# A change to a kernel

A Trainium2 kernel in raw Bass. Each change is traced through the code before it is run; then its result is given, and at the end why.

## The inputs

The reference program's inputs, by name, type and shape:

~~~text
x: float32 [64, 128, 128]
adj: float32 [64, 128, 128]
L0_gnn_widths: float32 [20]
L0_gnn_offsets: float32 [20]
L0_gnn_w_in2f: float32 [128, 128]
L0_gnn_fw1: float32 [20, 128]
L0_gnn_fb1: float32 [128]
L0_gnn_fw2: float32 [128, 128]
L0_gnn_fb2: float32 [128]
L0_gnn_ow1: float32 [128, 128]
L0_gnn_ob1: float32 [128]
L0_gnn_ow2: float32 [128, 128]
L0_gnn_ob2: float32 [128]
L1_gnn_W: float32 [128, 128]
L1_gnn_b: float32 [128]
~~~

## The kernel

This version passes the check below. Parts that the changes do not touch are left out, as marked.

~~~python
import math
from contextlib import ExitStack
import concourse.bass as bass
from concourse import mybir
F32 = mybir.dt.float32
BF16 = mybir.dt.bfloat16
U32 = mybir.dt.uint32
I32 = mybir.dt.int32
ALU = mybir.AluOpType
ACT = mybir.ActivationFunctionType
AX = mybir.AxisListType
B, N, C, R = 64, 128, 128, 20
PAIRS = B // 2
G = 2
TAB = 34
MAIN = 5
SLOTS = G * (MAIN + 1)
GROUPS, PER = SLOTS // 4, 4
RING = 3
UNROLL = 2 * RING
FIRST = 2 * C + 4 + R
PACKED = FIRST + 4 * C
CUTOFF = 5.0
LN2 = math.log(2.0)
CLAMP = 40.0
EPS = 1e-5
MAGIC = 1.5 * 2.0 ** 23
COS = [(-1.0) ** k * (math.pi / 10) ** (2 * k) / math.factorial(2 * k) for k in range(7)]
GRAPH_OF = [0, 0, 0, 0, 0, 0, 1, 1, 1, 1, 1, 1]
def build(nc, x, xT, adj, adjT, weights, biases, out):
    ctx = ExitStack()
    with ctx:
        def sb(name, shape, dt=F32):
            return ctx.enter_context(nc.sbuf_tensor(name, shape, dt))
        def pb(name, shape):
            return ctx.enter_context(nc.psum_tensor(name, shape, F32))
        def sem(name):
            return ctx.enter_context(nc.semaphore(name))
# ... lines 39 to 49 left out
        fw1s = packed[:, C:2 * C]
        FB1, OB1, width_c, noff_c = (packed[:, 2 * C + k:2 * C + k + 1] for k in range(4))
        fw1T = packed[:, 2 * C + 4:FIRST]
        fw2s, ow1s, ow2s, WTs = (packed[:, FIRST + k * C:FIRST + (k + 1) * C] for k in range(4))
# ... lines 54 to 67 left out
        ADJ = sb("ADJ", [N, UNROLL, G * N])
        XT = sb("XT", [C, RING, G * N])
        KEY = sb("KEY", [N, G, N])
        KEY2 = sb("KEY2", [N, G, N])
        IDX = sb("IDX", [N, G, 16], U32)
# ... lines 73 to 75 left out
        SEL = sb("SEL", [N, G, N])
# ... lines 77 to 80 left out
        SV = sb("SV", [N, RING, 2, SLOTS])
        RC = sb("RC", [N, RING, SLOTS])
        VB = sb("VB", [N, SLOTS, 32])
# ... lines 84 to 86 left out
        YT = sb("YT", [N, RING, 2 * G, C + TAB])
        M0 = sb("M0", [N, RING, G * N])
        YW0 = sb("YW0", [N, RING, G, C])
        SQ = sb("SQ", [N, GROUPS * N])
        FT = sb("FT", [N, RING, GROUPS * N])
        negs = sb("negs", [N, G * N])
        news = sb("news", [N, 8])
        flags = sb("flags", [N, 8])
        E = sb("E", [C, PER, GROUPS * N])
        S = sb("S", [C, RING, PER, GROUPS * N])
        P = sb("P", [N, GROUPS, PER * C])
        OH = sb("OH", [N, SLOTS, N])
        AGG = sb("AGG", [C, G * N])
        X = sb("X", [N, RING, G * C])
        XB = sb("XB", [N, RING, G * C])
        HM = sb("HM", [C, G * N])
        L2 = sb("L2", [C, G * N])
        S2 = sb("S2", [C, G * N])
        Z = sb("Z", [N, G * C])
        st = sb("st", [N, 2, G, 6])
# ... lines 107 to 111 left out
        ADN = sb("ADN", [N, RING, G * N])
# ... lines 113 to 116 left out
        U = sb("U", [N, G * C])
        V = sb("V", [N, G * C])
        Z2 = sb("Z2", [N, G * C])
        OUT = sb("OUT", [N, RING, G * C])
# ... lines 121 to 130 left out
        H = pb("H", [N, PER, 512])
        Wb = [pb(f"Wb{k}", [N, PER * C]) for k in range(2)]
        AG = pb("AG", [N, 512])
        M = pb("M", [N, 512])
        HH = H[:, :, 0:GROUPS * N]
        T1, T2, T3, T4 = (H[:, k, 0:G * N].rearrange("p (g c) -> p g c", g=G) for k in range(4))
        RANK = M[:, 504:506]
        GO = M[:, 0:G * (C + TAB)].rearrange("p (g c) -> p g c", g=G)
        def pair(t):
            return t.rearrange("p (g c) -> p g c", g=G)
        w_dma = sem("w_dma")
# ... lines 142 to 156 left out
        names = ("key_ready top8_ready key2_ready top16_ready over_ready idx_ready cnt_ready news_ready rank_mm rank_ready sela_ready sel_ready "
                 "y_mm y_ready gather_mm yo_ready rel_ready mask_ready picked_ready slots_ready vb_ready "
                 "m0_ready yw0_ready rc_ready bcast_mm sq_ready f_ready neg_ready h_mm hb_mm e_ready s_ready "
                 "agg_mm agg_ready ow1_mm e2_ready s2_ready ow2_mm xb_ready z_ready "
                 "x1_ready a2_mm ns_ready a2_ready out_mm rn_ready u_ready v_ready z2_ready out_ready "
                 "flags_ready st_ready mv_ready rs_ready shift_ready").split()
        s = {k: sem(k) for k in names}
# ... lines 164 to 175 left out
        gnames = ("rc y_mm y_ready pick bcast f h_mm hm l s w_mm p scat add agg "
                  "ow1_mm hm_ready l2_ready s2_ready ow2_mm z_ready xb_ready "
                  "x1_ready a2_mm ns_ready a2_ready out_mm rn_ready u_ready v_ready out_ready mv_ready rs_ready shift_ready").split()
        gs = {k: sem("g_" + k) for k in gnames}
        def wait(eng, which, value):
            if not isinstance(value, int) or value > 0:
                eng.wait_ge(which, value)
        block = ctx.enter_context(nc.Block())
        LAG = {"A": 0, "B1": 1, "B2": 2, "C1": 3, "N1": 4, "C2": 4, "N2": 5}
        AHEAD = 2
        def steps(eng, step, lag=LAG["N2"]):
            first = lag + 1
            rolls = (PAIRS - first) // UNROLL
            for t in range(first):
                step(t, t // UNROLL, t % UNROLL)
            with eng.Fori(0, rolls) as q:
                for k in range(UNROLL):
                    c = first + k
                    step(q * UNROLL + c, q + c // UNROLL, c % UNROLL)
            for t in range(first + UNROLL * rolls, PAIRS + lag):
                step(t, t // UNROLL, t % UNROLL)
        def on(t, stage):
            return not isinstance(t, int) or 0 <= t - LAG[stage] < PAIRS
        def w_bank(r, g):
            return (GROUPS * r + g) % 2
        def slot(r, lag=0):
            return (r - lag) % RING
        def turn(cyc, r, lag, ring=RING):
            return cyc * (UNROLL // ring) + (r - lag) // ring, (r - lag) % ring
        def load_a(sp, n, r):
            wait(sp, s["y_mm"], n - 2)
            sp.dma_start(XT[:, slot(r), :], xT[n]).then_inc(loadA[r], 16)
            wait(sp, s["key_ready"], n - 5)
            wait(sp, s["m0_ready"], n - 5)
            wait(sp, s["neg_ready"], n - 5)
            wait(sp, s["a2_mm"], n - 5)
            sp.dma_start(ADJ[:, r, :], adjT[n]).then_inc(loadA[r], 16)
        def load_x(sp, n, r):
            wait(sp, s["xb_ready"], n - 2)
            sp.dma_start(X[:, r, :], x[n]).then_inc(loadX[r], 16)
        def load_d(sp, n, r):
            wait(sp, s["ns_ready"], n - 2)
            sp.dma_start(ADN[:, r, :], adj[n]).then_inc(loadD[r], 16)
        @block.sync
        def _(sp):
# ... lines 221 to 225 left out
            def step(t, cyc, r):
                def has(lag):
                    return not isinstance(t, int) or 0 <= t - lag < PAIRS
                if has(0) and not (isinstance(t, int) and t == 0):
                    load_a(sp, t, r)
                if has(LAG["B2"]):
                    load_x(sp, t - LAG["B2"], slot(r, LAG["B2"]))
                if has(LAG["C2"]):
                    load_d(sp, t - LAG["C2"], slot(r, LAG["C2"]))
                lag = LAG["N2"] + AHEAD
                if has(lag):
                    rr = turn(cyc, r, lag)[1]
                    wait(sp, s["out_ready"], t - lag + 1)
                    sp.dma_start(out[t - lag], OUT[:, rr, :]).then_inc(stored[rr], 16)
            steps(sp, step, LAG["N2"] + AHEAD)
            for r in range(RING):
                sp.wait_ge(stored[r], 16 * ((PAIRS - r + RING - 1) // RING))
            sp.wait_ge(flag_ready, 1)
            general = sp.value_load(flag_i[0:1, 0:1], min_val=0, max_val=1)
            with sp.If(general > 0):
                with sp.Fori(0, PAIRS) as n:
                    sp.dma_start(ADJ[:, 0, :], adjT[n]).then_inc(g_load, 16)
                    sp.dma_start(ADN[:, 0, :], adj[n]).then_inc(g_load, 16)
# ... lines 249 to 255 left out
        POOL_HOT = range(7, 12)
        def one_hot(eng, q, idx, w):
            return eng.tensor_scalar(OH[:, q, :], iota[:], idx, w, ALU.is_equal, ALU.mult)
        @block.gpsimd
        def _(pool):
# ... lines 261 to 263 left out
            def step(t, cyc, r):
                if on(t, "B2"):
                    wait(pool, scat_mm[1], t - 2)
                    wait(pool, scat_mm[2], t - 2)
                    c, rr = turn(cyc, r, 2)
                    wait(pool, loadX[rr], c * 16 + 16)
                    wait(pool, s["z_ready"], t - 4)
                    nc.gpsimd.tensor_tensor(pair(XB[:, rr, :]), pair(X[:, rr, :]),
                                            ob2_bc.unsqueeze(1).broadcast_to([N, G, C]), ALU.add).then_inc(s["xb_ready"], 1)
                    for q in POOL_HOT:
                        last = one_hot(nc.gpsimd, q, SV[:, rr, 1, q:q + 1], RC[:, rr, q:q + 1])
                        if q % PER == PER - 1:
                            last.then_inc(oh_pool[q // PER], 1)
                if on(t, "C2"):
                    rr = slot(r, 4)
                    wait(pool, s["v_ready"], t - 3)
                    wait(pool, s["out_ready"], t - 4)
                    nc.gpsimd.tensor_tensor(Z2[:], V[:], X1[:, rr, :], ALU.add).then_inc(s["z2_ready"], 1)
                if on(t, "A"):
                    wait(pool, s["slots_ready"], t + 1)
                    val = SV[:, slot(r), 0, :]
                    nc.gpsimd.tensor_tensor(usq[:], val, val, ALU.mult)
                    nc.gpsimd.tensor_scalar(live[:], val, 0.0, None, ALU.is_gt)
                    nc.gpsimd.drain()
                    nc.gpsimd.tensor_scalar(acc[:], usq[:], COS[6], COS[5], ALU.mult, ALU.add)
                    for k in range(4, -1, -1):
                        nc.gpsimd.drain()
                        nc.gpsimd.tensor_tensor(acc[:], acc[:], usq[:], ALU.mult)
                        nc.gpsimd.drain()
                        nc.gpsimd.tensor_scalar(acc[:], acc[:], 1.0, COS[k], ALU.mult, ALU.add)
                    nc.gpsimd.drain()
                    nc.gpsimd.tensor_tensor(acc[:], acc[:], acc[:], ALU.mult)
                    nc.gpsimd.drain()
                    nc.gpsimd.tensor_tensor(RC[:, slot(r), :], acc[:], live[:], ALU.mult).then_inc(s["rc_ready"], 1)
                    if isinstance(t, int) and t == 0:
                        pool.wait_ge(v_setup, 1)
                    wait(pool, s["agg_mm"], t - 2)
                    wait(pool, s["y_ready"], t + 1)
                    nc.gpsimd.tensor_tensor(YW0[:, slot(r), :, :], YT[:, slot(r), 0:2 * G:2, 0:C],
                                            W0_bc[:].unsqueeze(1).broadcast_to([N, G, C]), ALU.mult).then_inc(s["yw0_ready"], 1)
                    nc.gpsimd.drain()
            steps(pool, step)
        def act_rstd(act, q, value, k0, k1):
            act.wait_ge(q["mv_ready"], value)
            nc.scalar.activation(lnv[:, k0:k1, :], mv[:, k0:k1, :, 1], ACT.Ln, bias=EPSC)
            nc.scalar.drain()
            nc.scalar.activation(rstd[:, k0:k1, :], lnv[:, k0:k1, :], ACT.Exp, scale=-0.5).then_inc(q["rs_ready"], 1)
        def act_norm(act, q, value, k, src, dst, done):
            act.wait_ge(q["shift_ready"], value)
            for g in range(G):
                last = nc.scalar.activation(dst[:, g * C:(g + 1) * C], src[:, g * C:(g + 1) * C], ACT.Identity,
                                            bias=shift[:, k, g:g + 1], scale=rstd[:, k, g:g + 1])
            last.then_inc(done, 1)
        def act_rowsum(act, q, n, rr):
            wait(act, q["rn_ready"], n)
            for g in range(G):
                last = nc.scalar.activation(scrap[:, g * N:(g + 1) * N], ADN[:, rr, g * N:(g + 1) * N], ACT.Identity, accum_out=ns[:, g:g + 1])
            last.then_inc(q["ns_ready"], 1)
        def act_a2(act, q, n):
            act.wait_ge(q["a2_mm"], n + 1)
            nc.scalar.copy(pair(A2[:]), T3).then_inc(q["a2_ready"], 1)
        @block.scalar
        def _(act):
            nc.scalar.preload_act_table_set("natural_log_exp_and_others")
            act.wait_ge(v_c0, 1)
            def w0_gauss():
                act.wait_ge(v_c1, 1)
                nc.scalar.activation(f0[:, 0:1], noff_c, ACT.Square)
                nc.scalar.drain()
                nc.scalar.activation(f0[:, 1:2], f0[:, 0:1], ACT.Exp, scale=coef_c).then_inc(a_c1, 1)
            def w0_soft():
                act.wait_ge(v_c2, 1)
                nc.scalar.activation(s0[:, 1:2], s0[:, 0:1], ACT.Exp)
                nc.scalar.drain()
                nc.scalar.activation(s0[:, 2:3], s0[:, 1:2], ACT.Ln, bias=0.5, scale=0.5).then_inc(a_c2, 1)
            def step(t, cyc, r):
                n1, n2 = on(t, "N1"), on(t, "N2")
                if on(t, "C1"):
                    act.wait_ge(s["agg_mm"], t - 2)
                    wait(act, s["ow1_mm"], t - 3)
                    nc.scalar.copy(AGG[:], AG[:, 0:G * N]).then_inc(s["agg_ready"], 1)
                if on(t, "A") or on(t, "C1"):
                    wait(act, s["flags_ready"], t)
                if on(t, "A"):
                    c, ra = turn(cyc, r, 0, UNROLL)
                    act.wait_ge(loadA[ra], c * 32 + 32)
                    nc.scalar.activation(negs[:], ADJ[:, ra, :], ACT.Relu, scale=-1.0,
                                         accum_out=news[:, 0:1]).then_inc(s["neg_ready"], 1)
                if on(t, "C2"):
                    c, rr = turn(cyc, r, 4)
                    act.wait_ge(loadD[rr], c * 16 + 16)
                    act_rowsum(act, s, t - 4, rr)
                if on(t, "A"):
                    act.wait_ge(s["y_mm"], t + 1)
                    wait(act, p_ready[2], t - 2)
                    nc.scalar.copy(YT[:, slot(r), 0:2 * G:2, 0:C], pair(M[:, 0:G * C])).then_inc(s["y_ready"], 1)
                if isinstance(t, int) and t == 0:
                    w0_gauss()
                    w0_soft()
                if n1 or n2:
                    act_rstd(act, s, t - 3, 0 if n1 else 1, 2 if n2 else 1)
                if on(t, "B1"):
                    act.wait_ge(s["h_mm"], t)
                    nc.scalar.activation(E[:, 0:2, :], HH[:, 0:2, :], ACT.Exp, bias=FB1)
                    act.wait_ge(s["hb_mm"], t)
                    nc.scalar.activation(E[:, 2:PER, :], HH[:, 2:PER, :], ACT.Exp, bias=FB1).then_inc(s["e_ready"], 1)
                if n1:
                    act_norm(act, s, t - 3, 0, Z, X1[:, slot(r, 4), :], s["x1_ready"])
                if n2:
                    c, rr = turn(cyc, r, 5)
                    if not isinstance(t, int) or t - 5 >= RING:
                        act.wait_ge(stored[rr], c * 16)
                    act_norm(act, s, t - 3, 1, Z2, OUT[:, rr, :], s["out_ready"])
                if on(t, "C1"):
                    act.wait_ge(s["ow1_mm"], t - 2)
                    nc.scalar.activation(pair(L2[:]), T1, ACT.Exp, bias=OB1, accum_out=news[:, 5:6]).then_inc(s["e2_ready"], 1)
                    wait(act, s["ow2_mm"], t - 3)
                    act.wait_ge(s["e2_ready"], t - 2)
                    nc.scalar.activation(S2[:], L2[:], ACT.Ln, bias=0.5, scale=0.5).then_inc(s["s2_ready"], 1)
                if on(t, "A"):
                    act.wait_ge(s["gather_mm"], t + 1)
                    nc.scalar.copy(YT[:, slot(r), 1:2 * G:2, :], GO).then_inc(s["yo_ready"], 1)
                if on(t, "C2"):
                    act_a2(act, s, t - 4)
                if on(t, "B1"):
                    act.wait_ge(s["e_ready"], t)
                    nc.scalar.activation(S[:, slot(r, 1), :, :], E[:], ACT.Ln, bias=0.5, scale=0.5).then_inc(s["s_ready"], 1)
                if on(t, "A"):
                    act.wait_ge(s["slots_ready"], t + 1)
                    wait(act, s["bcast_mm"], t)
                    nc.scalar.copy(VB[:], SV[:, slot(r), 0, :].unsqueeze(2).broadcast_to([N, SLOTS, 32])).then_inc(s["vb_ready"], 1)
                    act.wait_ge(s["bcast_mm"], t + 1)
                    nc.scalar.activation(SQ[:], M[:, 0:GROUPS * N], ACT.Square, bias=noff_c).then_inc(s["sq_ready"], 1)
                    nc.scalar.drain()
                    nc.scalar.activation(FT[:, slot(r), :], SQ[:], ACT.Exp, scale=coef_c).then_inc(s["f_ready"], 1)
            steps(act, step)
            act.wait_ge(flag_ready, 1)
            general = act.value_load(flag_i[0:1, 0:1], min_val=0, max_val=1)
            with act.If(general > 0):
                with act.Fori(0, PAIRS) as n:
                    act.wait_ge(g_load, n * 64 + 64)
                    for g in range(G):
                        act.wait_ge(gs["y_mm"], n * 2 + (g + 1))
                        nc.scalar.copy(YT[:, 0, 0, 0:C], M[:, 0:C]).then_inc(gs["y_ready"], 1)
                        with act.Fori(0, N // PER) as i:
                            m = n * (G * N // PER) + i + g * (N // PER)
                            act.wait_ge(gs["bcast"], m + 1)
                            nc.scalar.activation(SQ[:, 0:N], M[:, 0:N], ACT.Square, bias=noff_c)
                            nc.scalar.drain()
                            nc.scalar.activation(FT[:, 0, 0:N], SQ[:, 0:N], ACT.Exp, scale=coef_c).then_inc(gs["f"], 1)
                            act.wait_ge(gs["hm"], m + 1)
                            nc.scalar.activation(E[:, :, 0:N], E[:, :, 0:N], ACT.Exp)
                            nc.scalar.drain()
                            nc.scalar.activation(E[:, :, 0:N], E[:, :, 0:N], ACT.Ln, bias=0.5, scale=0.5).then_inc(gs["l"], 1)
                    act.wait_ge(gs["hm_ready"], n + 1)
                    nc.scalar.activation(L2[:], HM[:], ACT.Exp)
                    nc.scalar.drain()
                    nc.scalar.activation(L2[:], L2[:], ACT.Ln, bias=0.5, scale=0.5).then_inc(gs["l2_ready"], 1)
                    act_rstd(act, gs, n * 2 + 1, 0, 1)
                    act_norm(act, gs, n * 2 + 1, 0, Z, X1[:, 0, :], gs["x1_ready"])
                    act_rowsum(act, gs, n, 0)
                    act_a2(act, gs, n)
                    act_rstd(act, gs, n * 2 + 2, 1, 2)
                    act_norm(act, gs, n * 2 + 2, 1, Z2, OUT[:, 0, :], gs["out_ready"])
                act.nop()
        def v_residual(v, q, n, rr):
            v.wait_ge(q["ow2_mm"], n + 1)
            v.wait_ge(q["xb_ready"], n + 1)
            nc.vector.tensor_tensor(pair(Z[:]), T2, pair(XB[:, rr, :]), ALU.add).then_inc(q["z_ready"], 1)
        def v_stats(src, k):
            for g in range(G):
                last = nc.vector.bn_stats(st[:, k, g, :], src[:, g * C:(g + 1) * C])
            return last
        def v_moments(k):
            for g in range(G):
                last = nc.vector.bn_aggr(mv[:, k, g, :], st[:, k, g, :])
            return last
        def v_shift(v, q, value, k0, k1):
            v.wait_ge(q["rs_ready"], value)
            nc.vector.scalar_tensor_tensor(shift[:, k0:k1, :], mv[:, k0:k1, :, 0], -1.0, rstd[:, k0:k1, :],
                                           ALU.mult, ALU.mult).then_inc(q["shift_ready"], 1)
        def v_rn(v, q, n):
            v.wait_ge(q["ns_ready"], n + 1)
            nc.vector.reciprocal(rn[:], ns[:]).then_inc(q["rn_ready"], 1)
        def v_scale(v, q, n):
            v.wait_ge(q["rn_ready"], n + 1)
            v.wait_ge(q["out_mm"], n + 1)
            for g in range(G):
                last = nc.vector.scalar_tensor_tensor(U[:, g * C:(g + 1) * C], T4[:, g, :], rn[:, g:g + 1], bL_bc,
                                                      ALU.mult, ALU.add)
            last.then_inc(q["u_ready"], 1)
        def v_leaky(v, q, n):
            v.wait_ge(q["u_ready"], n + 1)
            nc.vector.scalar_tensor_tensor(V[:], U[:], 0.01, U[:], ALU.mult, ALU.max).then_inc(q["v_ready"], 1)
        @block.vector
        def _(v):
            nc.vector.memset(ones[:], 1.0)
            nc.vector.memset(ones_h[:], 1.0)
            nc.vector.memset(flags[:], 0.0)
            nc.vector.memset(news[:], 0.0)
            nc.vector.memset(YT[:, :, :, C + TAB - 1:C + TAB], 0.0)
            nc.vector.memset(EPSC, EPS)
            v.wait_ge(pool_consts, 2)
# ... lines 467 to 473 left out
            def columns():
                v.wait_ge(w_dma, 16)
                nc.vector.tensor_scalar(noff_c, noff_c, -1.0, None, ALU.mult)
                nc.vector.tensor_tensor(coef_c, width_c, width_c, ALU.mult)
                nc.vector.tensor_scalar(FB1L, FB1, LN2, None, ALU.subtract)
                nc.vector.tensor_scalar(OB1L, OB1, LN2, None, ALU.subtract)
                nc.vector.drain()
                nc.vector.reciprocal(coef_c, coef_c)
                nc.vector.drain()
                nc.vector.tensor_scalar(coef_c, coef_c, -0.5, None, ALU.mult).then_inc(v_c1, 1)
            def w0_hidden():
                v.wait_ge(pe_c1, 1)
                nc.vector.tensor_scalar(s0[:, 0:1], AG[:, 0:1], FB1, CLAMP, ALU.add, ALU.min).then_inc(v_c2, 1)
            def w0_columns():
                v.wait_ge(a_c2, 1)
                nc.vector.scalar_tensor_tensor(s0[:, 3:4], AG[:, 0:1], FB1L, s0[:, 2:3], ALU.add, ALU.max)
                nc.vector.drain()
                nc.vector.tensor_scalar(S2[:, 0:N], ones[:], s0[:, 3:4], None, ALU.mult).then_inc(v_c2, 1)
            def w0_rows():
                v.wait_ge(c_dma, 32)
                v.wait_ge(pe_c2, 1)
                nc.vector.tensor_tensor(W0_bc[:], AG[:, 0:C], b2_bc, ALU.add)
                nc.vector.drain().then_inc(v_setup, 1)
# ... lines 497 to 505 left out
                nc.vector.tensor_copy(b2_mid[:], b2_res[:])
                nc.vector.drain()
                nc.vector.tensor_tensor(b2_res[:], b2_res[:], b2_mid[:], ALU.subtract)
                nc.vector.tensor_scalar(b2_sel[:], b2_hi[:], ident[:, 0:1], None, ALU.mult)
                nc.vector.drain()
                nc.vector.scalar_tensor_tensor(b2_sel[:], b2_mid[:], ident[:, 1:2], b2_sel[:], ALU.mult, ALU.add)
                nc.vector.drain()
                nc.vector.scalar_tensor_tensor(b2_sel[:], b2_res[:], ident[:, 2:3], b2_sel[:], ALU.mult, ALU.add)
                nc.vector.drain()
                for t in range(PER):
                    last = nc.vector.tensor_copy(b2_rows[:, t, :], b2_sel[:])
                last.then_inc(v_setup, 1)
            def times_y(t, r, rr, g):
                v.wait_ge(w_mm[g], t - 1)
                wait(v, scat_mm[g], t - 2)
                y = YT[:, rr, :, 0:C]
                if g != 1:
                    y = YT[:, rr, g, 0:C].unsqueeze(1).broadcast_to([N, PER, C])
                nc.vector.tensor_tensor(P[:, g, :].rearrange("p (t c) -> p t c", t=PER),
                                        Wb[w_bank(r, g)][:].rearrange("p (t c) -> p t c", t=PER), y, ALU.mult).then_inc(p_ready[g], 1)
            def hot(rr, q):
                last = one_hot(nc.vector, q, SV[:, rr, 1, q:q + 1], RC[:, rr, q:q + 1])
                if q % PER == PER - 1 or q + 1 in POOL_HOT:
                    last.then_inc(oh_ready[q // PER], 1)
            def step(t, cyc, r):
                a, b2, c1, n1, c2, n2 = (on(t, k) for k in ("A", "B2", "C1", "N1", "C2", "N2"))
                ra, rb = slot(r), slot(r, 2)
                tab = YT[:, ra, 0:2 * G:2, C:C + TAB]
                ovt = YT[:, ra, 1:2 * G:2, C:C + TAB]
                c, rd = turn(cyc, r, 0, UNROLL)
                if a:
                    v.wait_ge(loadA[rd], c * 32 + 32)
                    nc.vector.scalar_tensor_tensor(KEY[:], pair(ADJ[:, rd, :]), CUTOFF, pair(ADJ[:, rd, :]),
                                                   ALU.is_lt, ALU.mult).then_inc(s["key_ready"], 1)
                if n1:
                    v.wait_ge(s["z_ready"], t - 3)
                    last = v_stats(Z, 0)
                if n2:
                    v.wait_ge(s["z2_ready"], t - 4)
                    last = v_stats(Z2, 1)
                if n1 or n2:
                    last.then_inc(s["st_ready"], 1)
                if a:
                    v.wait_ge(s["key_ready"], t + 1)
                    wait(v, s["agg_mm"], t - 2)
                    nc.vector.tensor_scalar(M0[:, ra, :], ADJ[:, rd, :], 0.0, None, ALU.is_equal).then_inc(s["m0_ready"], 1)
                    for g in range(G):
                        last = nc.vector.max(tab[:, g, 0:8], KEY[:, g, :])
                    last.then_inc(s["top8_ready"], 1)
                if isinstance(t, int) and t == 0:
                    columns()
                if b2:
                    v.wait_ge(s["rc_ready"], t - 1)
# ... lines 559 to 567 left out
                if a:
# ... lines 569 to 571 left out
                    for g in range(G):
                        nc.vector.max_index(IDX[:, g, 0:8], tab[:, g, 0:8], KEY[:, g, :])
                if isinstance(t, int) and t == 0:
                    w0_hidden()
                if n1:
                    last = v_moments(0)
                if n2:
                    last = v_moments(1)
                if n1 or n2:
                    last.then_inc(s["mv_ready"], 1)
                if b2:
                    if a:
                        v.wait_ge(s["key2_ready"], t + 1)
                    hot(rb, 2)
                elif a:
                    nc.vector.drain()
                if a:
                    for g in range(G):
                        last = nc.vector.max(tab[:, g, 8:16], KEY2[:, g, :])
                    last.then_inc(s["top16_ready"], 1)
                if b2:
                    hot(rb, 3)
                    times_y(t, r, rb, 0)
                if a:
                    v.wait_ge(s["top16_ready"], t + 1)
                    nc.vector.tensor_scalar(over[:], tab[:, :, MAIN:16], 0.0, None, ALU.is_gt).then_inc(s["over_ready"], 1)
                if n1 or n2:
                    v_shift(v, s, t - 3, 0 if n1 else 1, 2 if n2 else 1)
                if a:
                    v.wait_ge(s["over_ready"], t + 1)
                    with nc.allow_low_precision(reason="whole numbers up to 11"):
                        nc.vector.tensor_reduce(cnt[:, ra, :], over[:], AX.X, ALU.add).then_inc(s["cnt_ready"], 1)
                if isinstance(t, int) and t == 1:
                    w0_rows()
                if a:
                    for g in range(G):
                        last = nc.vector.max_index(IDX[:, g, 8:16], tab[:, g, 8:16], KEY2[:, g, :])
                    last.then_inc(s["idx_ready"], 1)
                    nc.vector.tensor_copy(news[:, 1:3], tab[:, :, 15])
                if b2:
                    times_y(t, r, rb, 1)
                if a:
                    v.wait_ge(s["idx_ready"], t + 1)
                    nc.vector.tensor_copy(tab[:, :, 16:32], IDX[:])
                    v.wait_ge(s["rank_mm"], t + 1)
                    nc.vector.tensor_copy(tab[:, :, 32], RANK).then_inc(s["rank_ready"], 1)
                if b2:
                    wait(v, scat_mm[1], t - 2)
                    hot(rb, 4)
                if a:
                    v.wait_ge(s["rank_ready"], t + 1)
                    nc.vector.tensor_tensor(end[:], tab[:, :, 32], cnt[:, ra, :], ALU.add)
                    for g in range(G):
                        last = nc.vector.tensor_scalar(SELa[:, g, :], iota[:], tab[:, g, 32:33], None, ALU.is_ge)
                    last.then_inc(s["sela_ready"], 1)
                if b2:
                    hot(rb, 5)
                if a:
                    v.wait_ge(s["sela_ready"], t + 1)
                    wait(v, s["gather_mm"], t)
                    for g in range(G):
                        last = nc.vector.scalar_tensor_tensor(SEL[:, g, :], iota[:], end[:, g:g + 1], SELa[:, g, :],
                                                              ALU.is_lt, ALU.mult)
                    last.then_inc(s["sel_ready"], 1)
                    nc.vector.tensor_scalar(news[:, 3:5], end[:], float(N), None, ALU.subtract).then_inc(s["news_ready"], 1)
                if isinstance(t, int) and t == 0:
                    w0_columns()
                if isinstance(t, int) and t == 1:
                    bias_rows()
                if b2:
                    hot(rb, 6)
                    times_y(t, r, rb, 2)
                if a:
                    v.wait_ge(s["yo_ready"], t + 1)
                    nc.vector.tensor_scalar(rel[:], ovt[:, :, 32], part5[:, 0:1], -1.0, ALU.subtract, ALU.mult).then_inc(s["rel_ready"], 1)
                    for g, q in ((0, 0), (1, 8)):
                        nc.vector.tensor_copy(SV[:, ra, :, q:q + 4],
                                              tab[:, g, 0:32].rearrange("p (k c) -> p k c", k=2)[:, :, 0:4])
                    nc.vector.tensor_copy(SV[:, ra, :, 4:8:2],
                                          tab[:, :, 0:32].rearrange("p g (k c) -> p k g c", k=2)[:, :, :, 4])
                if a:
                    v.wait_ge(s["rel_ready"], t + 1)
                    nc.vector.tensor_tensor(mask[:], iota[:, 0:16].unsqueeze(1).broadcast_to([N, G, 16]),
                                            rel[:].unsqueeze(2).broadcast_to([N, G, 16]), ALU.is_equal).then_inc(s["mask_ready"], 1)
                if a or c1:
                    if a:
                        v.wait_ge(s["news_ready"], t + 1)
                        v.wait_ge(s["neg_ready"], t + 1)
                    if c1:
                        v.wait_ge(s["e2_ready"], t - 2)
                    nc.vector.tensor_tensor(flags[:, 0:6], flags[:, 0:6], news[:, 0:6], ALU.max).then_inc(s["flags_ready"], 1)
                if c2:
                    v_rn(v, s, t - 4)
                if a:
                    v.wait_ge(s["mask_ready"], t + 1)
                    nc.vector.tensor_tensor(picked[:], ovt[:, :, 0:32].rearrange("p g (k c) -> p g k c", k=2),
                                            mask[:].unsqueeze(2).broadcast_to([N, G, 2, 16]), ALU.mult).then_inc(s["picked_ready"], 1)
                if a:
                    v.wait_ge(s["picked_ready"], t + 1)
                    nc.vector.tensor_reduce(SV[:, ra, :, 5:8:2].rearrange("p k g -> p g k"), picked[:],
                                            AX.X, ALU.add).then_inc(s["slots_ready"], 1)
                if c1:
                    v_residual(v, s, t - 3, slot(r, 3))
                if c2:
                    v_scale(v, s, t - 4)
                    wait(v, s["z2_ready"], t - 4)
                    v_leaky(v, s, t - 4)
            steps(v, step)
            nc.vector.drain()
            nc.vector.tensor_scalar(flags[:, 5:6], flags[:, 5:6], math.exp(CLAMP), None, ALU.subtract)
            nc.vector.drain()
            nc.vector.tensor_reduce(flag1[:], flags[:], AX.X, ALU.max)
            nc.vector.drain()
            nc.vector.tensor_scalar(flag2[:], flag1[:], 0.0, None, ALU.is_gt).then_inc(flag_v, 1)
            v.wait_ge(flag_pe, 1)
            nc.vector.tensor_scalar(flag_i[:], M[0:1, 0:1], 0.0, None, ALU.is_gt).then_inc(flag_ready, 1)
            v.wait_ge(flag_ready, 1)
            general = v.value_load(flag_i[0:1, 0:1], min_val=0, max_val=1)
            with v.If(general > 0):
                with v.Fori(0, PAIRS) as n:
                    v.wait_ge(g_load, n * 64 + 64)
                    nc.vector.tensor_scalar(g_k[:], ADJ[:, 0, :], 0.1, MAGIC, ALU.mult, ALU.add)
                    nc.vector.drain()
                    nc.vector.tensor_scalar(g_k[:], g_k[:], MAGIC, None, ALU.subtract)
                    nc.vector.drain()
                    nc.vector.scalar_tensor_tensor(g_u[:], g_k[:], -10.0, ADJ[:, 0, :], ALU.mult, ALU.add)
                    nc.vector.drain()
                    nc.vector.tensor_tensor(g_u[:], g_u[:], g_u[:], ALU.mult)
# ... lines 700 to 710 left out
                    nc.vector.memset(AGG[:], 0.0)
                    nc.vector.tensor_tensor(pair(XB[:, 0, :]), pair(X[:, 0, :]),
                                            ob2_bc.unsqueeze(1).broadcast_to([N, G, C]), ALU.add).then_inc(gs["xb_ready"], 1)
                    nc.vector.drain()
                    for g in range(G):
                        with v.Fori(0, N // PER) as i:
# ... lines 717 to 731 left out
                            nc.vector.tensor_tensor(P[:, 0, :].rearrange("p (t c) -> p t c", t=PER),
                                                    Wb[0][:].rearrange("p (t c) -> p t c", t=PER),
                                                    YT[:, 0, 0, 0:C].unsqueeze(1).broadcast_to([N, PER, C]), ALU.mult)
                            nc.vector.drain().then_inc(gs["p"], 1)
                            v.wait_ge(gs["scat"], m + 1)
                            nc.vector.tensor_tensor(AGG[:, g * N:(g + 1) * N], AG[:, 0:N], AGG[:, g * N:(g + 1) * N], ALU.add)
                            nc.vector.drain()
                    nc.vector.drain().then_inc(gs["agg"], 1)
                    v.wait_ge(gs["ow1_mm"], n + 1)
                    nc.vector.tensor_scalar(pair(HM[:]), T1, OB1, CLAMP, ALU.add, ALU.min).then_inc(gs["hm_ready"], 1)
                    v.wait_ge(gs["l2_ready"], n + 1)
                    nc.vector.scalar_tensor_tensor(pair(S2[:]), T1, OB1L, pair(L2[:]), ALU.add, ALU.max).then_inc(gs["s2_ready"], 1)
                    v_residual(v, gs, n, 0)
                    nc.vector.drain()
                    v_stats(Z, 0)
# ... lines 747 to 760 left out
        def mm(o, w, m, start=True, stop=True):
            return nc.tensor.matmul(o, w, m, start=start, stop=stop)
        def pe_ow1(pe, q, n):
            for g in range(G):
                last = mm(T1[:, g, :], ow1s, AGG[:, g * N:(g + 1) * N])
            last.then_inc(q["ow1_mm"], 1)
        def pe_ow2(pe, q, n):
            pe.wait_ge(q["s2_ready"], n + 1)
            for g in range(G):
                last = mm(T2[:, g, :], S2[:, g * N:(g + 1) * N], ow2s)
            last.then_inc(q["ow2_mm"], 1)
        def pe_agg2(pe, q, n, rr, ra):
            pe.wait_ge(q["x1_ready"], n + 1)
            for g in range(G):
                last = mm(T3[:, g, :], X1[:, rr, g * C:(g + 1) * C], ADJ[:, ra, g * N:(g + 1) * N])
            last.then_inc(q["a2_mm"], 1)
        def pe_out(pe, q, n):
            pe.wait_ge(q["a2_ready"], n + 1)
            for g in range(G):
                last = mm(T4[:, g, :], A2[:, g * N:(g + 1) * N], WTs)
            last.then_inc(q["out_mm"], 1)
        def filter_out(rr, g, src, W):
            mm(W, ones_h[:], b2_rows[:].rearrange("p t c -> p (t c)"), stop=False)
            for t in range(PER):
                last = mm(W[:, t * C:(t + 1) * C], src[:, rr, t, g * N:(g + 1) * N], fw2s, start=False, stop=(t == PER - 1))
            return last
        @block.tensor
        def _(pe):
            pe.wait_ge(v_c0, 1)
            pe.wait_ge(w_dma, 16)
            def w0_out():
                pe.wait_ge(v_c2, 2)
                pe.wait_ge(c_dma, 32)
                mm(AG[:, 0:C], S2[:, 0:N], fw2s).then_inc(pe_c2, 1)
            def hidden(rr, i0, i1):
                for i in range(i0, i1):
                    last = mm(H[:, i, 0:GROUPS * N], fw1s[32 * i:32 * i + R, :], FT[32 * i:32 * i + R, rr, :])
                return last
            def w_group(t, r, rr, g):
                pe.wait_ge(s["s_ready"], t - 1)
                if g == 2:
                    pe.wait_ge(p_ready[0], t - 1)
                else:
                    wait(pe, p_ready[g + 1], t - 2)
                filter_out(rr, g, S, Wb[w_bank(r, g)][:]).then_inc(w_mm[g], 1)
            def scatter(t, rr, g):
                pe.wait_ge(p_ready[g], t - 1)
                if PER * g not in POOL_HOT:
                    pe.wait_ge(oh_ready[g], t - 1)
                if PER * g + PER - 1 in POOL_HOT:
                    pe.wait_ge(oh_pool[g], t - 1)
                for i in range(PER):
                    q = PER * g + i
                    h = GRAPH_OF[q]
                    if q == MAIN + 1:
                        zeros(t, rr, 0)
                    last = mm(AG[:, h * N:(h + 1) * N], P[:, g, i * C:(i + 1) * C], OH[:, q, :],
                              start=(q in (0, MAIN + 1)), stop=False)
                last.then_inc(scat_mm[g], 1)
            def zeros(t, rr, h):
                return mm(AG[:, h * N:(h + 1) * N], YW0[:, rr, h, :], M0[:, rr, h * N:(h + 1) * N], start=False)
            def rank(t, r):
                pe.wait_ge(s["cnt_ready"], t + 1)
                pe.wait_ge(s["y_ready"], t + 1)
                mm(RANK, upper[:], cnt[:, slot(r), :]).then_inc(s["rank_mm"], 1)
            def gather(t, r):
                pe.wait_ge(s["sel_ready"], t + 1)
                pe.wait_ge(s["rank_ready"], t + 1)
                for g in range(G):
                    last = mm(GO[:, g, :], SEL[:, g, :], YT[:, slot(r), 2 * g, :])
                last.then_inc(s["gather_mm"], 1)
            def step(t, cyc, r):
                early = isinstance(t, int) and t < 2
                r1, r2, r4 = slot(r, 1), slot(r, 2), slot(r, 4)
                if isinstance(t, int) and t == 2:
                    pe.wait_ge(v_setup, 2)
                if on(t, "B2"):
                    w_group(t, r, r2, 0)
                if on(t, "A"):
                    c, ra = turn(cyc, r, 0, UNROLL)
                    pe.wait_ge(loadA[ra], c * 32 + 32)
                    wait(pe, s["sq_ready"], t)
                    for g in range(G):
                        last = mm(M[:, g * C:(g + 1) * C], XT[:, slot(r), g * N:(g + 1) * N], win)
                    last.then_inc(s["y_mm"], 1)
                wait(pe, s["z_ready"], min(t - 3, PAIRS) if isinstance(t, int) else t - 3)
                wait(pe, s["u_ready"], t - 4)
                if early:
                    if t == 0:
                        pe.wait_ge(a_c1, 1)
                        mm(AG[:, 0:1], fw1s[0:R, :], f0[0:R, 1:2]).then_inc(pe_c1, 1)
                    rank(t, r)
                    if t == 0:
                        gather(t, r)
                        w0_out()
                if on(t, "B1"):
                    pe.wait_ge(s["f_ready"], t)
                    hidden(r1, 0, 2).then_inc(s["h_mm"], 1)
                if on(t, "B2"):
                    w_group(t, r, r2, 1)
                if early:
                    if t == 1:
                        gather(t, r)
                if on(t, "B1"):
                    hidden(r1, 2, PER).then_inc(s["hb_mm"], 1)
                if on(t, "B2"):
                    wait(pe, s["agg_ready"], t - 2)
                    scatter(t, r2, 0)
                if on(t, "A") and not early:
                    rank(t, r)
                if on(t, "B2"):
                    w_group(t, r, r2, 2)
                if on(t, "B1") and (on(t, "C1") or on(t, "C2")):
                    pe.wait_ge(s["e_ready"], t)
                if on(t, "C1"):
                    pe.wait_ge(s["agg_ready"], t - 2)
                    pe_ow1(pe, s, t - 3)
                if on(t, "C2"):
                    pe_agg2(pe, s, t - 4, r4, turn(cyc, r, 4, UNROLL)[1])
                if on(t, "A") and not early:
                    gather(t, r)
                if on(t, "B2"):
                    pe.wait_ge(s["yw0_ready"], t - 1)
                    pe.wait_ge(s["m0_ready"], t - 1)
                    scatter(t, r2, 1)
                if on(t, "C1"):
                    pe_ow2(pe, s, t - 3)
                if on(t, "C2"):
                    pe_out(pe, s, t - 4)
                if on(t, "B2"):
                    scatter(t, r2, 2)
                if on(t, "A"):
                    pe.wait_ge(s["yo_ready"], t + 1)
                    pe.wait_ge(s["vb_ready"], t + 1)
                    for g in range(GROUPS):
                        src = VB[:, PER * g:PER * g + PER, :].rearrange("p t r -> p (t r)")
                        last = nc.tensor.transpose(M[:, g * N:(g + 1) * N], src, ident[:])
                    last.then_inc(s["bcast_mm"], 1)
                if on(t, "B2"):
                    zeros(t, r2, 1).then_inc(s["agg_mm"], 1)
            steps(pe, step)
            pe.wait_ge(flag_v, 1)
            mm(M[0:1, 0:1], flag2[:], ones[:, 0:1]).then_inc(flag_pe, 1)
            pe.wait_ge(flag_ready, 1)
            general = pe.value_load(flag_i[0:1, 0:1], min_val=0, max_val=1)
            with pe.If(general > 0):
                with pe.Fori(0, PAIRS) as n:
                    pe.wait_ge(g_load, n * 64 + 64)
                    for g in range(G):
                        mm(M[:, 0:C], XT[:, 0, g * N:(g + 1) * N], win).then_inc(gs["y_mm"], 1)
                        with pe.Fori(0, N // PER) as i:
                            m = n * (G * N // PER) + i + g * (N // PER)
# ... lines 913 to 926 left out
                    pe_ow1(pe, gs, n)
                    pe_ow2(pe, gs, n)
                    pe_agg2(pe, gs, n, 0, 0)
                    pe_out(pe, gs, n)
                pe.nop()
def kernel(**inputs):
# ... lines 933 to 936 left out
    def pairs(a):
        return a.reshape(PAIRS, G, N, N).transpose(0, 2, 1, 3).reshape(PAIRS, N, G * N)
    def col(a):
        return a.reshape(-1, 1)
    given = {k.replace("_gnn", ""): _np.asarray(v) for k, v in inputs.items()}
    x, adj, fw1 = given["x"], given["adj"], given["L0_fw1"]
    def strips(a, fill):
        return _np.pad(a, ((0, 32 - R), (0, 0)), constant_values=fill)[None].repeat(N // 32, 0).reshape(N, a.shape[1])
# ... lines 945 to 957 left out
    for name, a in layouts.items():
        a = _np.ascontiguousarray(a)
        arrays[f"in_{name}"] = a
        args.append(nc.dram_tensor(f"in_{name}", a.shape, _mybir.dt.from_np(a.dtype), kind="ExternalInput").ap())
    args.append(nc.dram_tensor("result", (PAIRS, N, G * C), _mybir.dt.float32, kind="ExternalOutput").ap())
    build(nc, *args)
    r = _run(nc, [arrays], core_ids=[0])
    got = r.results[0]["result"]
    return _np.ascontiguousarray(got.reshape(PAIRS, N, G, C).transpose(0, 2, 1, 3).reshape(B, N, C))
~~~

## The check

Each version is built for the chip and then run in the instruction-level simulator with its race detector on. The run must end, and the outputs must be finite and agree with the reference within bounds. A version can fail by a data race, a semaphore race, a deadlock, NaN or inf, wrong values, a read of memory that it has not written, or a refusal by the build. The simulator fills memory that was never written with NaN and refuses most reads of bytes that still belong to an earlier tile.

## Change 1, to the kernel above

~~~diff
--- before.py
+++ after.py
@@ -336,14 +336,27 @@
                 nc.scalar.activation(s0[:, 1:2], s0[:, 0:1], ACT.Exp)
                 nc.scalar.drain()
                 nc.scalar.activation(s0[:, 2:3], s0[:, 1:2], ACT.Ln, bias=0.5, scale=0.5).then_inc(a_c2, 1)
+            def soft(t):
+                act.wait_ge(s["ow1_mm"], t - 2)
+                nc.scalar.activation(pair(L2[:]), T1, ACT.Exp, bias=OB1, accum_out=news[:, 5:6]).then_inc(s["e2_ready"], 1)
+                wait(act, s["ow2_mm"], t - 3)
+                act.wait_ge(s["e2_ready"], t - 2)
+                nc.scalar.activation(S2[:], L2[:], ACT.Ln, bias=0.5, scale=0.5).then_inc(s["s2_ready"], 1)
+            def overflow_rows(t, r):
+                act.wait_ge(s["gather_mm"], t + 1)
+                nc.scalar.copy(YT[:, slot(r), 1:2 * G:2, :], GO).then_inc(s["yo_ready"], 1)
             def step(t, cyc, r):
                 n1, n2 = on(t, "N1"), on(t, "N2")
+                early = isinstance(t, int) and t < 2
+                late = isinstance(t, int) and t > PAIRS + 1
                 if on(t, "C1"):
                     act.wait_ge(s["agg_mm"], t - 2)
                     wait(act, s["ow1_mm"], t - 3)
                     nc.scalar.copy(AGG[:], AG[:, 0:G * N]).then_inc(s["agg_ready"], 1)
                 if on(t, "A") or on(t, "C1"):
                     wait(act, s["flags_ready"], t)
+                if on(t, "C1") and late:
+                    soft(t)
                 if on(t, "A"):
                     c, ra = turn(cyc, r, 0, UNROLL)
                     act.wait_ge(loadA[ra], c * 32 + 32)
@@ -360,11 +373,14 @@
                 if isinstance(t, int) and t == 0:
                     w0_gauss()
                     w0_soft()
+                    overflow_rows(t, r)
                 if n1 or n2:
                     act_rstd(act, s, t - 3, 0 if n1 else 1, 2 if n2 else 1)
                 if on(t, "B1"):
                     act.wait_ge(s["h_mm"], t)
                     nc.scalar.activation(E[:, 0:2, :], HH[:, 0:2, :], ACT.Exp, bias=FB1)
+                    if early:
+                        overflow_rows(t, r)
                     act.wait_ge(s["hb_mm"], t)
                     nc.scalar.activation(E[:, 2:PER, :], HH[:, 2:PER, :], ACT.Exp, bias=FB1).then_inc(s["e_ready"], 1)
                 if n1:
@@ -374,15 +390,10 @@
                     if not isinstance(t, int) or t - 5 >= RING:
                         act.wait_ge(stored[rr], c * 16)
                     act_norm(act, s, t - 3, 1, Z2, OUT[:, rr, :], s["out_ready"])
-                if on(t, "C1"):
-                    act.wait_ge(s["ow1_mm"], t - 2)
-                    nc.scalar.activation(pair(L2[:]), T1, ACT.Exp, bias=OB1, accum_out=news[:, 5:6]).then_inc(s["e2_ready"], 1)
-                    wait(act, s["ow2_mm"], t - 3)
-                    act.wait_ge(s["e2_ready"], t - 2)
-                    nc.scalar.activation(S2[:], L2[:], ACT.Ln, bias=0.5, scale=0.5).then_inc(s["s2_ready"], 1)
-                if on(t, "A"):
-                    act.wait_ge(s["gather_mm"], t + 1)
-                    nc.scalar.copy(YT[:, slot(r), 1:2 * G:2, :], GO).then_inc(s["yo_ready"], 1)
+                if on(t, "C1") and not late:
+                    soft(t)
+                if on(t, "A") and not early:
+                    overflow_rows(t, r)
                 if on(t, "C2"):
                     act_a2(act, s, t - 4)
                 if on(t, "B1"):
@@ -529,6 +540,7 @@
                     last.then_inc(oh_ready[q // PER], 1)
             def step(t, cyc, r):
                 a, b2, c1, n1, c2, n2 = (on(t, k) for k in ("A", "B2", "C1", "N1", "C2", "N2"))
+                late = isinstance(t, int) and t > PAIRS + 1
                 ra, rb = slot(r), slot(r, 2)
                 tab = YT[:, ra, 0:2 * G:2, C:C + TAB]
                 ovt = YT[:, ra, 1:2 * G:2, C:C + TAB]
@@ -597,6 +609,8 @@
                     nc.vector.tensor_scalar(over[:], tab[:, :, MAIN:16], 0.0, None, ALU.is_gt).then_inc(s["over_ready"], 1)
                 if n1 or n2:
                     v_shift(v, s, t - 3, 0 if n1 else 1, 2 if n2 else 1)
+                if c1 and late:
+                    v_residual(v, s, t - 3, slot(r, 3))
                 if a:
                     v.wait_ge(s["over_ready"], t + 1)
                     with nc.allow_low_precision(reason="whole numbers up to 11"):
@@ -670,7 +684,7 @@
                     v.wait_ge(s["picked_ready"], t + 1)
                     nc.vector.tensor_reduce(SV[:, ra, :, 5:8:2].rearrange("p k g -> p g k"), picked[:],
                                             AX.X, ALU.add).then_inc(s["slots_ready"], 1)
-                if c1:
+                if c1 and not late:
                     v_residual(v, s, t - 3, slot(r, 3))
                 if c2:
                     v_scale(v, s, t - 4)
@@ -831,6 +845,7 @@
                 last.then_inc(s["gather_mm"], 1)
             def step(t, cyc, r):
                 early = isinstance(t, int) and t < 2
+                late = isinstance(t, int) and t > PAIRS + 1
                 r1, r2, r4 = slot(r, 1), slot(r, 2), slot(r, 4)
                 if isinstance(t, int) and t == 2:
                     pe.wait_ge(v_setup, 2)
@@ -875,6 +890,8 @@
                 if on(t, "C1"):
                     pe.wait_ge(s["agg_ready"], t - 2)
                     pe_ow1(pe, s, t - 3)
+                    if late:
+                        pe_ow2(pe, s, t - 3)
                 if on(t, "C2"):
                     pe_agg2(pe, s, t - 4, r4, turn(cyc, r, 4, UNROLL)[1])
                 if on(t, "A") and not early:
@@ -883,7 +900,7 @@
                     pe.wait_ge(s["yw0_ready"], t - 1)
                     pe.wait_ge(s["m0_ready"], t - 1)
                     scatter(t, r2, 1)
-                if on(t, "C1"):
+                if on(t, "C1") and not late:
                     pe_ow2(pe, s, t - 3)
                 if on(t, "C2"):
                     pe_out(pe, s, t - 4)
~~~

### Trace

**Step 1. The diff, hunk by hunk.**
- Scalar: `soft(t)` wraps the two C1 activations. It touches T1 (H bank 0), L2, S2, `news[:,5:6]`, e2_ready and s2_ready, and waits on ow1_mm, ow2_mm and e2_ready.
- Scalar: `overflow_rows` wraps the GO copy (bank M to YT), with gather_mm and yo_ready.
- Scalar: with `late`, `soft` runs right after the flags_ready wait. With `early`, `overflow_rows` runs at t=0 after w0_soft, or at t=1 between the two E activations.
- Vector: with `late`, `v_residual` (T2, XB, Z, z_ready) moves up to just after `v_shift`.
- Tensor: with `late`, `pe_ow2` (S2, T2, ow2_mm) moves to just after `pe_ow1`, ahead of `pe_agg2`.

**Step 2. How often does each moved block run?**
For scalar, vector and tensor, `first` = 6 and rolls = (32-6)//6 = 4. Static steps are therefore 0..5 and 30..36. `early` covers t=0 and 1. At t=0 B1 is off, so only the call under `t == 0` fires. At t=1 only the B1 call fires. From t=2 on, `not early` fires. That is one yo_ready increment per A step. `late` means t > 33, and C1 is on for t=3..34, so `late` with C1 is t=34 alone. Inside Fori t is not an int, so both flags are False there. The counts stay consistent.

**Step 3. t=0: can `overflow_rows` block something it needs?**
It waits gather_mm >= 1. Tensor does pe_c1, rank, gather, then w0_out. Vector gives v_c2 in w0_hidden and sel_ready before w0_columns, which waits a_c2. Scalar raises a_c2 in w0_soft, ahead of the copy. No other scalar block was on between the old and new places except VB, which still follows. The order is effectively unchanged.

**Step 4. t=1: does the GO copy between the E halves deadlock or collide?**
Scalar waits h_mm >= 1, runs Exp on HH[:,0:2], then waits gather_mm >= 2. Tensor at t=1 issues rank(1), `hidden(r1, 0, 2)`, gather(1), then `hidden(r1, 2, PER)`. The gather comes before hb_mm and needs nothing from the second E half. Its sel_ready >= 2 comes from vector, whose printed waits there are gather_mm >= 1 and pe_c2, both from t=0. Some vector lines (559 to 571) and the start of bias_rows are left out; bias_rows runs after sel_ready. The copy reads bank M while tensor writes H banks 2 and 3, so the banks differ. The next writes to M, the transposes, wait `yo_ready` at t+1. This place closes.

**Step 5. t=34: which stages are on?**
A, B1 and B2 are off (34-2 = 32). C1 handles pair 31, N1 and C2 pair 30, N2 pair 29.

**Step 6. Scalar and tensor at t=34: is there a cycle?**
Scalar: agg_mm >= 32 (zeros at t=33), ow1_mm >= 31, AGG copy, agg_ready = 32. flags_ready >= 34 is met by t=0..33, one each. Then `soft`: ow1_mm >= 32.
Tensor: z_ready >= min(31,32) = 31 and u_ready >= 30, both from vector's t=33. Then agg_ready >= 32, ow1(31), and `pe_ow2`, which waits s2_ready >= 32.
Scalar continues with the L2 Exp (e2_ready 32), ow2_mm >= 31 (given at t=33), e2_ready >= 32, the S2 Ln, and s2_ready 32. Tensor then gives ow2_mm 32. None of this waits on anything vector does at t=34, so there is no cycle. The new L2 write follows the old Ln read, because ow1_mm 32 is behind agg_ready 32, later on the strict FIFO scalar queue. S2 is safe by ow2_mm >= 31. T2 was read before z_ready 31.

**Step 7. Vector at t=34: what protects Z?**
Z is one buffer: `Z = sb("Z", [N, G * C])`, without a ring. Vector takes stats of Z (pair 30), raises mv_ready 31, then runs `v_shift`: wait rs_ready >= 31, raise shift_ready 31. Scalar then runs `act_norm(act, s, t - 3, 0, Z, X1[...], s["x1_ready"])`: wait shift_ready >= 31, then two activations that read Z of pair 30.
The moved `v_residual(v, s, 31, ...)` comes immediately after `v_shift`. It waits `ow2_mm` >= 32 and `xb_ready` >= 32, then writes all of Z with pair 31.
Question: does either wait imply that scalar has finished reading Z?

**Step 8. The waits followed back.**
xb_ready 32 is Pool's B2 at t=33. Its waits are scat_mm, loadX and z_ready >= 29; none follows the norm of pair 30.
ow2_mm 32 follows s2_ready 32. In the old order `soft` stood after `act_norm` for N1 on scalar, so s2_ready implied that the Z read had finished. Tensor's `pe_ow2` also stood behind `pe_agg2`, which waits x1_ready >= 31. Both implied orders go with the removed blocks. Now s2_ready is raised before act_rowsum, act_rstd and act_norm, and `pe_ow2` is ahead of `pe_agg2`. Vector itself has no x1_ready wait in the printed lines, and nothing stands between `v_shift` and `v_residual` at t=34.

**Step 9. Is the overlap real in time?**
Scalar's N1 norm can start only after shift_ready 31, raised by the vector instruction directly before `v_residual`. Scalar raises rs_ready 31 after s2_ready 32 in its own order, so ow2_mm 32, two matmuls later, is likely there by the time v_shift ends. The write of Z by vector and its read by scalar then start almost together. Engines are independent and only semaphores order them. Even if timing happened to favour the read, no edge exists for a race detector to find. If the write wins, X1 of pair 30 also takes values from pair 31.

**Step 10. Other places.**
The flags max at t=34 waits e2_ready >= 32, which is met. `pe_agg2` still waits x1_ready 31, which scalar gives without needing the new z_ready. The stats reads of Z are on vector, ahead of `mv_ready` 31, which scalar waits for before it raises `rs_ready` 31; `v_shift` waits for that, ahead of the write. Z2 is written by Pool and is unaffected. PSUM banks 0, 1 and 2 keep their ordering. No new buffer or operand appears.

**Step 11. Weighing.**
The early moves close. The late moves terminate, but they strip the only ordering between scalar's read of Z for pair 30 and vector's overwrite for pair 31 at t=34. It is missing on every schedule, and detection of a data race comes before any comparison of outputs. The forecast is a data race on Z.

Verdict before the run: it fails with a data race (chance of passing: 4 in 100).

### Result

The version failed with a data race.

~~~text
RaceCondition: Single-core race (core 0)
READ(Z) without proper synchronization with prior op WRITE(Z) which is DVE instruction #1777, but this READ is only synchronized with DVE instructions through #1776.
Prior Instruction I-3196 : DVE TensorTensor wait:S[xb_ready]>=32 out=[dt.float32@Z_set:[[256, 128], [1, 256]]] in=[dt.float32@H_set+512:[[2048, 128], [1, 256]], dt.float32@XB_set+256:[[768, 128], [1, 256]]] op=AluOpType.add  update:S[z_ready]++1
Current Instruction I-1701 : ACT Activation wait:S[shift_ready]>=31 out=[dt.float32@X1_set:[[768, 128], [1, 128]]] in=[dt.float32@Z_set:[[256, 128], [1, 128]], dt.float32@shift_set:[[4, 128], [1, 1]], dt.float32@rstd_set:[[4, 128], [1, 1]], 0] func=ActivationFunctionType.Identity 
~~~

## Trying a fix

Steps 7 and 8 found this fault. DVE's moved TensorTensor (`xb_ready` >= 32) writes Z for pair 31; ACT's Activation behind `shift_ready` >= 31 reads pair 30. The late `v_residual` lacks the edge: it needs `x1_ready` >= 31, which is `t - 3`.

~~~diff
--- before.py
+++ after.py
@@ -611,4 +611,5 @@
                     v_shift(v, s, t - 3, 0 if n1 else 1, 2 if n2 else 1)
                 if c1 and late:
+                    v.wait_ge(s["x1_ready"], t - 3)
                     v_residual(v, s, t - 3, slot(r, 3))
                 if a:
~~~

At t=34 `x1_ready` 31 is raised by the last norm of pair 30, so both Z reads precede the write. Scalar needs only `shift_ready` 31, which vector gives first, so no cycle appears. The 32nd increment follows `shift_ready` 32 at t=35, behind the new wait, so the semaphore does not race. Bank T2 and S2 keep their waits. What remains is a second fault hidden by the first, which the left-out lines could hold; it seems unlikely. Chance of passing: 93 in 100.

The patched version passed the check.

The pass confirms that the wait removes the race on Z and that no second fault shows; the patched version was not run on a chip. The patch cures the fault and keeps every move; the add may no longer overlap the norm's reads of Z, and that overlap was the fault itself. The same wait before the late `pe_ow2` should also serve, untested. "Scalar needs only `shift_ready` 31" is false: before that norm it also waits, among others, `ow1_mm` >= 32 and `mv_ready` >= 31, both met without the new Z.

## Why change 1 failed

The deciding rule is in the Trainium skill's architecture overview: engines run in parallel and only semaphores order them. Before the change, Z was protected by queue positions: `soft` behind `act_norm` on scalar, and `pe_ow2` behind `pe_agg2` on tensor. A chip is exposed too: X1 of pair 30 could be computed from pair 31's Z. That is not run.

The trace in hindsight. The forecast of a data race on Z was right, with the true cause. Steps 7 and 8 decided it. The report names the write as the prior operation; it neither bears out nor refutes step 9's guess that the two start almost together, and the missing edge does not rest on that guess.

Step 3 is false in "except VB": the VB copy stood after the old place of the GO copy, so nothing that is on at t=0 lay between. Step 4 is false in "printed waits there are gather_mm >= 1 and pe_c2, both from t=0": vector also waits, among others, `rank_mm` >= 2, which tensor's rank(1) gives at t=1 before gather(1). Its conclusion stands. Step 4 also passes over left-out vector lines; the patched version's pass shows no deadlock there in the simulator.

To carry over. When a block that overwrites a single-buffered tensor moves earlier together with the blocks feeding its waits, check for each reader on another engine whether those waits still imply that the read has finished, since the old order may have come only from queue positions that moved.
